# A change to a kernel

A Trainium2 kernel in raw Bass. Each change is traced through the code before it is run; then its result is given, and at the end why.

## The inputs

From the reference program:

~~~python
kernel_name = 'mk_conv_attn_hybrid_d2_conv_nchw256_r2_8e67aa'
~~~

The reference program's inputs, by name, type and shape:

~~~text
x: float32 [2, 128, 32, 32]
L0_conv_gn_weight: float32 [128]
L0_conv_gn_bias: float32 [128]
L0_conv_qkv_weight: float32 [384, 128]
L0_conv_out_weight: float32 [128, 128]
L0_conv_out_bias: float32 [128]
L1_attn_Wk: float32 [128, 128]
L1_attn_bk: float32 [128]
L1_attn_Wq: float32 [128, 128]
L1_attn_bq: float32 [128]
L1_attn_Wv: float32 [128, 128]
L1_attn_bv: float32 [128]
L1_attn_Wr: float32 [128, 128]
L1_attn_br: float32 [128]
L1_ffn_Wr: float32 [128, 8]
L1_ffn_br: float32 [8]
L1_ffn_ln_g: float32 [8, 128]
L1_ffn_ln_b: float32 [8, 128]
L1_ffn_W1: float32 [8, 128, 512]
L1_ffn_b1: float32 [8, 512]
L1_ffn_W2: float32 [8, 512, 128]
L1_ffn_b2: float32 [8, 128]
~~~

## The kernel

This version passes the check below. Parts that the changes do not touch are left out, as marked.

~~~python
import concourse.bass as bass
from concourse import mybir
from contextlib import ExitStack
from math import sqrt
def build_program(nc, x, gn_weight, gn_bias, qkv_weight, out_weight, out_bias, Wk, bk, Wq, bq, Wv, bv, Wr, br,
                  router_w, router_b, ln_g, ln_b, W1, b1, W2, b2, out):
    f32, f32r = mybir.dt.float32, mybir.dt.float32r
    i32, u32 = mybir.dt.int32, mybir.dt.uint32
    ALU, ACT, AX = mybir.AluOpType, mybir.ActivationFunctionType, mybir.AxisListType.X
    B, C, H_, W_ = x.shape
    L = H_ * W_
    P = 128
    J = L // P
    HALF = 512
    HEADS0, HD = 4, 32
    PAIRS = HEADS0 // 2
    UNITS = B * PAIRS
    QT, KT = L // P, L // P
    STEPS = 2 * KT
    SCORE_SCALE = 1.0 / sqrt(C)
    HEADS1, HK = 8, 16
    E, D, HID = W1.shape
# ... lines 23 to 31 stand in the diff
    with ctx:
        base = nc.sbuf_base
        room = [0]
        ctx.enter_context(nc.sbuf_tensor("slab", [P, 208 * 1024 - 512], mybir.dt.uint8))
        start = (base + 31) // 32 * 32
        def at(name, shape, dt, offset):
            size = 4
            for n in shape[1:]:
                size *= n
            return nc.alloc_sbuf_tensor_at(name, list(shape), dt, offset=start + offset), offset + size
        def sb(name, shape, dt=f32):
            t, end = at(name, shape, dt, room[0])
            room[0] = (end + 31) // 32 * 32
            return t
        def sem(name):
            return ctx.enter_context(nc.semaphore(name))
        w1 = sb("w1", [P, E, HID])
        bias1 = sb("bias1", [P, E, HID])
        w2 = sb("w2", [P, E, HC, D])
        bias2 = sb("bias2", [P, E, D])
        wT = sb("wT", [P, 8, P])
        vcol = sb("vcol", [P, 5 + 2 * E])
# ... lines 54 to 56 left out
        ident = sb("ident", [P, P])
        ones = sb("ones", [P, P])
# ... lines 59 to 67 left out
        t2 = sb("t2", [P, B, J, P])
# ... lines 69 to 72 left out
        wrow = attn[:, 0, :].rearrange("p (j c) -> p j c", j=8)
# ... lines 74 to 78 left out
        Qs = sb("Qs", [P, B, HEADS0, L], f32r)
        Ks = sb("Ks", [P, B, HEADS0, L], f32r)
# ... lines 81 to 90 left out
        XR, o = at("XR", [P, 2, P], f32, stack_at)
        XTT, o = at("XTT", [P, 2, P], f32, o)
        H1, o = at("H1", [P, 2, HID], f32, o)
# ... lines 94 to 101 stand in the diff
        gtmp = sb("gtmp", [P, B, 4])
        ve = sb("ve", [P, 2 + 3 * B, J])
# ... lines 104 to 113 stand in the diff
        qst = sb("qst", [P, J, HEADS1, 3])
        lg = sb("lg", [P, J, E])
# ... lines 116 to 119 left out
        wts = sb("wts", [P, B, J, 2])
# ... lines 121 to 126 left out
        tab = sb("tab", [1, B, TILES], i32)
        assert start + room[0] <= nc.sbuf_usable_end
        ps = ctx.enter_context(nc.psum_tensor("ps", [P, 8 * HALF], f32))
        def bank(i, n=1):
            return ps[:, i * HALF:(i + n) * HALF]
        ld_x = [sem(f"ld_x{b}") for b in range(B)]
# ... lines 133 to 142 stand in the diff
        dve_chain, pool_chain, act_chain = sem("dve_chain"), sem("pool_chain"), sem("act_chain")
# ... lines 144 to 150 stand in the diff
        qkv_ready, hi_ready, qk_split, v_sb = sem("qkv_ready"), sem("hi_ready"), sem("qk_split"), sem("v_sb")
        slot_ready, slot_used = sem("slot_ready"), sem("slot_used")
        mhl_ready, mrow_ready = sem("mhl_ready"), sem("mrow_ready")
        st_ready, exp_done, pv_done, o_used = sem("st_ready"), sem("exp_done"), sem("pv_done"), sem("o_used")
        proj_ready, t_sb, F_ready = sem("proj_ready"), sem("t_sb"), sem("F_ready")
        keys_ready, kneg_ready, ek_ready = sem("keys_ready"), sem("kneg_ready"), sem("ek_ready")
        qv_ready, qv_sb = sem("qv_ready"), sem("qv_sb")
        ekT_ready, ekT_sb = sem("ekT_ready"), sem("ekT_sb")
        qsub_ready, qexp_ready, qn_ready = sem("qsub_ready"), sem("qexp_ready"), sem("qn_ready")
        ctx_ready, ct_sb, m1_ready, m1_sb = sem("ctx_ready"), sem("ct_sb"), sem("m1_ready"), sem("m1_sb")
        qT_ready, qT_sb, att_ready, n2_ready = sem("qT_ready"), sem("qT_sb"), sem("att_ready"), sem("n2_ready")
        n2T_ready, n2T_sb, lg_ready = sem("n2T_ready"), sem("n2T_sb"), sem("lg_ready")
        lsub_ready, lexp_ready = sem("lsub_ready"), sem("lexp_ready")
        mask_ready, cum_ready, slots_ready, tab_ready = sem("mask_ready"), sem("cum_ready"), sem("slots_ready"), sem("tab_ready")
        x2_ready = sem("x2_ready")
        xT_ready, xT_sb, h_ready, h_sb = sem("xT_ready"), sem("xT_sb"), sem("h_ready"), sem("h_sb")
        g_ready, gT_ready, gT_sb = sem("g_ready"), sem("gT_ready"), sem("gT_sb")
        y_ready, y_sb = sem("y_ready"), sem("y_sb")
        mix_ready, outT_ready, out_sb = sem("mix_ready"), sem("outT_ready"), sem("out_sb")
        def head(u, hd):
            return 2 * (u % PAIRS) + hd
# ... lines 172 to 183 stand in the diff
                for s in range(LOOP_FROM, LOOP_FROM + 2):
                    step(s, turn)
            for s in range(LOOP_TO, LAST):
                step(s, 0)
        def is_tile(t):
            return 0 <= t < TILES
        block = ctx.enter_context(nc.Block())
# ... lines 191 to 199 stand in the diff
                rows += 1
# ... lines 201 to 210 stand in the diff
                sp.wait_ge(qk_split, 2 * b + 2)
                for hd in range(2):
                    n = head(u, hd)
                    rows = slice(n * HD, (n + 1) * HD)
                    for st, parts in ((Qs, (q_hi, q_hi, q_lo)), (Ks, (k_hi, k_lo, k_hi))):
# ... lines 216 to 238 stand in the diff
                    t = s + 2 * turn
                    if is_tile(s):
                        p = parity(b, s)
# ... lines 242 to 264 stand in the diff
            def link(ins):
                chain[0] += 1
                ins.then_inc(pool_chain, 1)
                pool.wait_ge(pool_chain, chain[0])
# ... lines 269 to 281 left out
            def rsqrt(i):
                n = 1 if i < B else J
                pool.wait_ge(var_ready, i + 1)
                nc.gpsimd.tensor_tensor(rstd[:, i, 0:n], ve[:, i, 0:n], minus_half[:, 0:n], ALU.pow).then_inc(rstd_ready, 1)
# ... lines 286 to 304 left out
            def scatter(b):
                pool.wait_ge(slots_ready, b + 1)
                pool.wait_ge(x2_ready, b + 1)
                for j in range(J):
                    for w in range(2):
                        pool.indirect_dma_start(xs[b][:, :], bass.IndirectOffsetOnAxis(ap=slots[:, b, w, j:j + 1], axis=0),
                                                X2[:, b, j, :], None).then_inc(scattered[b], 16)
# ... lines 312 to 340 stand in the diff
                                 ACT.Copy).then_inc(wT_sb, 1)
            def split(b):
# ... lines 343 to 346 left out
                nc.scalar.activation(q_hi[:, :], bank(4, 2), ACT.Copy, scale=SCORE_SCALE).then_inc(hi_ready, 1)
                act.wait_ge(qkv_ready, 3 * b + 2)
                nc.scalar.activation(k_hi[:, :], bank(6, 2), ACT.Copy).then_inc(hi_ready, 1)
                act.wait_ge(qkv_ready, 3 * b + 3)
                nc.scalar.activation(vT[:, b, :, :].rearrange("p t c -> p (t c)"), bank(2, 2), ACT.Copy).then_inc(v_sb, 1)
            def exps(u, step):
                s = u * STEPS + step
                act.wait_ge(st_ready, s + 1)
                if s >= 3:
                    act.wait_ge(pv_done, s - 2)
                nc.scalar.activation(probs[:, s % 3, :], bank(2 + 2 * (s % 2), 2), ACT.Exp).then_inc(exp_done, 1)
# ... lines 358 to 364 left out
            def a_keyT(b):
                act.wait_ge(ekT_ready, b + 1)
                nc.scalar.activation(xn[:, 1, :], bank(0, 2), ACT.Copy).then_inc(ekT_sb, 1)
            def a_query_exp(b):
# ... lines 369 to 371 left out
            def a_queryT(b):
                act.wait_ge(qT_ready, b + 1)
                nc.scalar.activation(QT_sb[:, :], bank(0, 2), ACT.Copy).then_inc(qT_sb, 1)
            def a_tokenT(b):
                act.wait_ge(n2T_ready, b + 1)
                nc.scalar.activation(QT_sb[:, :], bank(0, 2), ACT.Copy).then_inc(n2T_sb, 1)
# ... lines 378 to 392 stand in the diff
                    if is_tile(s):
                        p = parity(b, s)
                        act.wait_ge(h_sb, n + 1)
                        if TILES * b + s >= 2:
                            act.wait_ge(gT_ready, n - 1)
                        nc.scalar.activation(G[:, p, :], H1[:, p, :], ACT.Gelu).then_inc(g_ready, 1)
                    if is_tile(s - 1):
                        p = parity(b, s - 1)
# ... lines 401 to 417 stand in the diff
            pe.wait_ge(ld_vec, 16 * 7)
            n = 5 + 2 * E
            nc.tensor.transpose(ps[:, 2 * HALF:2 * HALF + n], vrow, ident[0:n, 0:n]).then_inc(vcol_ready, 1)
            pe.wait_ge(ld_wqkv, 16 * HEADS0)
            pe.wait_ge(ld_w, 16 * 5)
# ... lines 423 to 425 left out
            def group_stats(b):
                for i in range(2):
# ... lines 428 to 431 left out
                    src = gmv[:, b, 0:1] if i == 0 else gtmp[:, b, 1:2]
                    nc.tensor.matmul(ps[:, HALF + 2 * b + i:HALF + 2 * b + i + 1], gmat[:, :], src,
                                     start=True, stop=True).then_inc(gn_out, 1)
            def qkv(b):
# ... lines 436 to 446 left out
                    pe.wait_ge(v_sb, b)
                for t in range(KT):
# ... lines 449 to 478 stand in the diff
                    pe.wait_ge(v_sb, B)
                    pe.wait_ge(qk_split, 2 * B)
                    pe.wait_ge(ones_in, 16)
                for hd in range(2):
                    n = head(u, hd)
                    last = nc.tensor.matmul(bank(2 + 2 * (s % 2) + hd), Ks[0:STACK, b, n, kt * P:(kt + 1) * P],
                                            Qs[0:STACK, b, n, qh * HALF:(qh + 1) * HALF], start=True, stop=True)
                last.then_inc(st_ready, 1)
            def values(u, step):
                s = u * STEPS + step
                b, qh, kt = u // PAIRS, step // KT, step % KT
                o = 2 * u + qh
                pe.wait_ge(exp_done, s + 1)
                if kt == 0 and o >= 2:
                    pe.wait_ge(o_used, o - 1)
                for i in range(4):
                    n = head(u, i % 2)
                    w = vT[:, b, kt, n * HD:(n + 1) * HD] if i < 2 else ones[:, 0:HD]
                    last = nc.tensor.matmul(bank(6 + o % 2)[i * HD:(i + 1) * HD, :], w,
                                            probs[:, s % 3, (i % 2) * HALF:(i % 2 + 1) * HALF],
                                            start=kt == 0, stop=kt == KT - 1)
                last.then_inc(pv_done, 1)
            def t_project(b):
                pe.wait_ge(o_used, 4 * b + 4)
                pe.wait_ge(resid_ready, b + 1)
# ... lines 504 to 510 stand in the diff
                    last = nc.tensor.matmul(o, X[:, b, j::J], ident[:, :], start=False, stop=True)
                last.then_inc(proj_ready, 1)
            def t_keys(b):
# ... lines 514 to 518 left out
            def t_query_value(b):
# ... lines 520 to 550 left out
            def t_tokenT(b):
# ... lines 552 to 555 left out
            def t_logits(b):
# ... lines 557 to 561 left out
            def t_counts(b):
                pe.wait_ge(mask_ready, b + 1)
                m = mask[:, :, :].rearrange("p e j -> p (e j)")
# ... lines 565 to 658 stand in the diff
            def link(ins):
                chain[0] += 1
                ins.then_inc(dve_chain, 1)
                dve.wait_ge(dve_chain, chain[0])
            dve.wait_ge(vcol_ready, 1)
            nc.vector.tensor_copy(vcol[:, :], ps[:, 2 * HALF:2 * HALF + 5 + 2 * E]).then_inc(vcol_sb, 1)
# ... lines 665 to 689 left out
            def split(b):
                dve.wait_ge(hi_ready, 2 * b + 1)
                nc.vector.scalar_tensor_tensor(q_lo[:, :], bank(4, 2), SCORE_SCALE, q_hi[:, :].bitcast(f32), ALU.mult,
# ... lines 693 to 702 stand in the diff
                dve.wait_ge(slot_used, g)
                link(nc.vector.tensor_reduce(negm[:, :, :], pm[:, :, :, :], AX, ALU.max, negate=True))
                link(nc.vector.tensor_copy(mhl[:, :, 0, :], negm[:, :, :]))
# ... lines 706 to 716 stand in the diff
                dve.wait_ge(pv_done, u * STEPS + (qh + 1) * KT)
                if o:
                    dve.wait_ge(o_used, o)
                link(nc.vector.reciprocal(rec[:, :], bank(6 + o % 2)[64:128, :]))
                nc.vector.tensor_tensor(attn[64 * pair:64 * pair + 64, b, qh * HALF:(qh + 1) * HALF],
                                        bank(6 + o % 2)[0:64, :], rec[:, :], ALU.mult).then_inc(o_used, 1)
# ... lines 723 to 760 left out
            def v_context(b):
                dve.wait_ge(ctx_ready, b + 1)
                nc.vector.tensor_tensor(CT, ps[:, 0:P], bmask[:, :], ALU.mult).then_inc(ct_sb, 1)
# ... lines 764 to 766 left out
                nc.vector.tensor_scalar_mul(M1, ps[:, HALF:HALF + P], ksum[:, 1:2]).then_inc(m1_sb, 1)
            def v_attend(b):
                dve.wait_ge(att_ready, b + 1)
                t = t2[:, b, :, :].rearrange("p j c -> p (j c)")
                link(nc.vector.scalar_tensor_tensor(t, bank(0, 2), br_c, t, ALU.add, ALU.add))
# ... lines 772 to 778 stand in the diff
                def spread(i):
                    return lst2[:, :, i].unsqueeze(2).broadcast_to([P, J, E])
# ... lines 781 to 797 left out
                for w in range(2):
                    last = nc.vector.tensor_tensor(hot[:, w, :, :], iota_e[:, :].unsqueeze(2).broadcast_to([P, E, J]),
# ... lines 800 to 805 stand in the diff
                                                  seg[:, :, :].rearrange("p e j -> p (e j)"),
                                                  tot.rearrange("p e j -> p (e j)"), 0.0, ALU.mult, ALU.add))
# ... lines 808 to 820 left out
                nc.vector.tensor_copy(slots[:, b, :, :], slotf[:, :, :]).then_inc(slots_ready, 1)
                link(nc.vector.tensor_tensor(cmp, t_iota[:, :, :],
# ... lines 823 to 868 stand in the diff
                    n = TILES * b + s + 2 * turn
# ... lines 870 to 913 stand in the diff
_OUT = ((2, 128, 32, 32), 'float32')
# ... lines 915 to 930 left out
~~~

## The check

Each version is built for the chip and then run in the instruction-level simulator with its race detector on. The run must end, and the outputs must be finite and agree with the reference within bounds. A version can fail by a data race, a semaphore race, a deadlock, NaN or inf, wrong values, a read of memory that it has not written, or a refusal by the build. The simulator fills memory that was never written with NaN and refuses most reads of bytes that still belong to an earlier tile. The race detector takes semaphore waits and drains, with what follows from them, as order. Queue order serves between TensorE's matmuls and transposes, except in the row-tile case below; on another engine it does not order a compute instruction's write after an earlier compute instruction's read, whatever the distance. It also counts as data races, when nothing orders them, two engines on one PSUM bank and 32-partition quadrant, reads included; two matmuls from different row tiles of one tiling mode into one bank and quadrant; and two Pool instructions in which different Q7 cores both read or both write the same 16 partitions, the cores being counted from each operand's start partition. A wait on an engine's compute instruction covers its earlier compute instructions. Most reads of SBUF or PSUM bytes last written under another tensor's name are refused, padding included.

## Change 1, to the kernel above

~~~diff
--- before.py
+++ after.py
@@ -23,9 +23,13 @@
     HC = HID // P
     TILES = (2 * L + E * (P - 1)) // P
     EPS = 1e-5
+    STORE_LAG = 5
+    GROUPS = J // 2
     SPLIT = 3 * HD
     STACK = SPLIT + 2
-    RING = 2 * 2 * QT + 1
+    QH = QT // 2
+    RING = 2 * 2 * QH + 1
+    SLOTS = 2 * UNITS * RING
     xs = [nc.dram_tensor(f"expert_in_{b}", (TILES * P, D), f32).ap() for b in range(B)]
     ys = [nc.dram_tensor(f"expert_out_{b}", (TILES * P, D), f32).ap() for b in range(B)]
     ctx = ExitStack()
@@ -94,8 +98,8 @@
         G, o = at("G", [P, 2, HID], f32, o)
         GT, o = at("GT", [P, 2, HC, P], f32, o)
         Y, o = at("Y", [P, 2, D], f32, o)
-        YG, o = at("YG", [P, 2 * J, D], f32, o)
-        OUT, o = at("OUT", [P, L], f32, o)
+        YG, o = at("YG", [P, B, 2 * J, D], f32, o)
+        OUT, o = at("OUT", [P, B, L], f32, o)
         assert o <= stack_at + 2 * B * HEADS0 * L * 4
         gst = sb("gst", [P, B, 2, 6])
         gmv = sb("gmv", [P, B, 2])
@@ -104,10 +108,10 @@
         rstd = sb("rstd", [P, 2 + 3 * B, J])
         lst = sb("lst", [P, J, 6])
         lmv = sb("lmv", [P, J, 2])
-        pm = sb("pm", [P, 2, QT, 2])
-        negm = sb("negm", [P, 2, QT])
-        mhl = sb("mhl", [P, 2, 2, QT], f32r)
-        mrow = sb("mrow", [4 * QT, P], f32r)
+        pm = sb("pm", [P, 2, QH, 2])
+        negm = sb("negm", [P, 2, QH])
+        mhl = sb("mhl", [P, 2, 2, QH], f32r)
+        mrow = sb("mrow", [4 * QH, P], f32r)
         rec = sb("rec", [64, HALF])
         kneg = sb("kneg", [P, 2])
         ksum = sb("ksum", [P, 2])
@@ -133,10 +137,10 @@
         ld_wqkv, ld_w, ld_vec, ld_rows = sem("ld_wqkv"), sem("ld_w"), sem("ld_vec"), sem("ld_rows")
         ld_w1, ld_b1, ld_w2, ld_b2 = sem("ld_w1"), sem("ld_b1"), sem("ld_w2"), sem("ld_b2")
         stack_in = [sem(f"stack_in{u}") for u in range(UNITS)]
-        mrow_in = [sem(f"mrow_in{u}") for u in range(UNITS)]
+        mrow_in = [sem(f"mrow_in{u}_{h}") for u in range(UNITS) for h in range(2)]
         ones_in, xs_zeroed = sem("ones_in"), sem("xs_zeroed")
         scattered = [sem(f"scattered{b}") for b in range(B)]
-        gathered = [sem(f"gathered{b}") for b in range(B)]
+        gathered = [[sem(f"gathered{b}_{g}") for g in range(J // 2)] for b in range(B)]
         x_in = [sem("x_in_even"), sem("x_in_odd")]
         y_out = [sem("y_out_even"), sem("y_out_odd")]
         stored = sem("stored")
@@ -144,7 +148,7 @@
         ident_ready, consts_ready = sem("ident_ready"), sem("consts_ready")
         wT_ready, wT_sb = sem("wT_ready"), sem("wT_sb")
         vcol_ready, vcol_sb = sem("vcol_ready"), sem("vcol_sb")
-        bias_ready, bias_done, w1_scaled = sem("bias_ready"), sem("bias_done"), sem("w1_scaled")
+        bias_done, bias_added, w1_scaled = sem("bias_done"), sem("bias_added"), sem("w1_scaled")
         gn_in, gn_out = sem("gn_in"), sem("gn_out")
         var_ready, rstd_ready = sem("var_ready"), sem("rstd_ready")
         xn_ready, resid_ready = sem("xn_ready"), sem("resid_ready")
@@ -172,12 +176,25 @@
         LOOP_FROM, TURNS = 4, (TILES - 5) // 2
         LOOP_TO = LOOP_FROM + 2 * TURNS
         LAST = TILES + 2
+        def slots_by(s):
+            return min(SLOTS, RING + -(-(SLOTS - RING) * s // (2 * STEPS)))
+        BIAS_AT = {2 * STEPS + i: (2 * i, 2 * i + 1) for i in range(E // 2)}
+        LAYER1_AT = {2 * STEPS + 4: "project", 42: "keys", 44: "query_value", 47: "keyT", 49: "context",
+                     51: "queryT", 53: "attend", 61: "tokenT", 63: "logits"}
+        LAYER1_AT_TILE = {0: "project", 3: "keys", 5: "query_value", 7: "keyT", 9: "context", 11: "queryT",
+                          12: "attend", 17: "tokenT", 19: "logits", 21: "counts"}
         def parity(b, t):
             return (TILES * b + t) % 2
         def earlier(b, t, p):
             n = TILES * b + t
             return (n + 1 - p) // 2
-        def expert_steps(engine, b, step):
+        def expert_steps(engine, b, step, layer1):
+            if b == 0:
+                for s in range(LAST):
+                    step(s, 0)
+                    for part in layer1.get(LAYER1_AT_TILE.get(s), []):
+                        part(1)
+                return
             for s in range(LOOP_FROM):
                 step(s, 0)
             with engine.Fori(0, TURNS) as turn:
@@ -191,9 +208,6 @@
         @block.sync
         def _(sp):
             sp.dma_start(X[:, 0, :], x[0].rearrange("c h w -> c (h w)")).then_inc(ld_x[0], 16)
-            for n in range(HEADS0):
-                src = qkv_weight[n * SPLIT:(n + 1) * SPLIT, :].rearrange("(s i) c -> i s c", s=3)
-                sp.dma_start(wrow[n * HD:(n + 1) * HD, 0:3, :], src).then_inc(ld_wqkv, 16)
             rows = 0
             for v in (gn_weight, gn_bias, out_bias, bk, br):
                 sp.dma_start(vrow[rows:rows + 1, :], v.rearrange("(a c) -> a c", a=1)).then_inc(ld_vec, 16)
@@ -201,10 +215,10 @@
             for v in (ln_g, ln_b):
                 sp.dma_start(vrow[rows:rows + E, :], v).then_inc(ld_vec, 16)
                 rows += E
-            for n, w in enumerate((out_weight, Wq, Wv, Wk, Wr)):
-                sp.dma_start(wrow[:, 3 + n, :], w).then_inc(ld_w, 16)
             sp.dma_start(X[:, 1, :], x[1].rearrange("c h w -> c (h w)")).then_inc(ld_x[1], 16)
-            sp.dma_start(w1[:, :, :], W1.rearrange("e d h -> d e h")).then_inc(ld_w1, 16)
+            sp.wait_ge(consts_ready, 1)
+            sp.dma_start(Ks[SPLIT:STACK, :, :, :].bitcast(f32).rearrange("s b n (t q) -> s (b n t) q", q=P),
+                         ones[:, :]).then_inc(ones_in, 16)
             def stacks(u):
                 b = u // PAIRS
                 sp.wait_ge(hi_ready, 2 * b + 2)
@@ -216,23 +230,29 @@
                         for r, part in enumerate(parts):
                             sp.dma_start(st[r * HD:(r + 1) * HD, b, n, :].bitcast(f32),
                                          part[rows, :].bitcast(f32)).then_inc(stack_in[u], 16)
-            def max_rows(u):
-                b = u // PAIRS
-                sp.wait_ge(mrow_ready, u + 1)
+            def max_rows(u, qh):
+                b, k = u // PAIRS, 2 * u + qh
+                sp.wait_ge(mrow_ready, k + 1)
                 for hd in range(2):
-                    sp.dma_start(Qs[SPLIT:STACK, b, head(u, hd), :].bitcast(f32).rearrange("s (t q) -> s t q", t=QT),
-                                 mrow[hd * 2 * QT:(hd + 1) * 2 * QT, :].bitcast(f32)).then_inc(mrow_in[u], 16)
-            sp.wait_ge(consts_ready, 1)
-            sp.dma_start(Ks[SPLIT:STACK, :, :, :].bitcast(f32).rearrange("s b n (t q) -> s (b n t) q", q=P),
-                         ones[:, :]).then_inc(ones_in, 16)
+                    dst = Qs[SPLIT:STACK, b, head(u, hd), qh * HALF:(qh + 1) * HALF]
+                    sp.dma_start(dst.bitcast(f32).rearrange("s (t q) -> s t q", t=QH),
+                                 mrow[hd * 2 * QH:(hd + 1) * 2 * QH, :].bitcast(f32)).then_inc(mrow_in[k], 16)
             stacks(0)
             stacks(1)
+            max_rows(0, 0)
             stacks(2)
             stacks(3)
+            sp.dma_start(w1[:, :, :], W1.rearrange("e d h -> d e h")).then_inc(ld_w1, 16)
+            max_rows(0, 1)
+            sp.dma_start(bias1[:, :, :].rearrange("p e h -> p (e h)"),
+                         b1.rearrange("(a e) h -> a (e h)", a=1).broadcast_to([P, E * HID])).then_inc(ld_b1, 16)
+            max_rows(1, 0)
             for e in range(E):
                 sp.dma_start(w2[:, e, :, :], W2[e].rearrange("(c p) d -> p c d", p=P)).then_inc(ld_w2, 16)
-            for u in range(UNITS):
-                max_rows(u)
+            sp.dma_start(bias2[:, :, :].rearrange("p e h -> p (e h)"),
+                         b2.rearrange("(a e) h -> a (e h)", a=1).broadcast_to([P, E * D])).then_inc(ld_b2, 16)
+            for k in range(3, 2 * UNITS):
+                max_rows(k // 2, k % 2)
             def expert_io(b):
                 sp.wait_ge(scattered[b], 16 * 2 * J)
                 def step(s, turn):
@@ -242,23 +262,24 @@
                         if TILES * b + s >= 2:
                             sp.wait_ge(xT_ready, TILES * b - 1 + t)
                         sp.dma_start(XR[:, p, :], xs[b][bass.ts(t, P), :]).then_inc(x_in[p], 16)
-                    if is_tile(s - 3):
-                        p = parity(b, s - 3)
-                        sp.wait_ge(y_sb, TILES * b + t - 2)
-                        sp.dma_start(ys[b][bass.ts(t - 3, P), :], Y[:, p, :]).then_inc(y_out[p], 16)
-                for s in range(3):
+                    if is_tile(s - STORE_LAG):
+                        p = parity(b, s - STORE_LAG)
+                        sp.wait_ge(y_sb, TILES * b + t - STORE_LAG + 1)
+                        sp.dma_start(ys[b][bass.ts(t - STORE_LAG, P), :], Y[:, p, :]).then_inc(y_out[p], 16)
+                turns = (TILES - STORE_LAG) // 2
+                for s in range(STORE_LAG):
                     step(s, 0)
-                with sp.Fori(0, (TILES - 3) // 2) as turn:
-                    for s in (3, 4):
+                with sp.Fori(0, turns) as turn:
+                    for s in range(STORE_LAG, STORE_LAG + 2):
                         step(s, turn)
-                for s in range(3 + 2 * ((TILES - 3) // 2), TILES + 3):
+                for s in range(STORE_LAG + 2 * turns, TILES + STORE_LAG):
                     step(s, 0)
             for b in range(B):
                 expert_io(b)
             for b in range(B):
-                sp.wait_ge(out_sb, b + 1)
-                sp.dma_start(out[b].rearrange("c h w -> c (h w)"), OUT[:, :]).then_inc(stored, 16)
-                sp.wait_ge(stored, 16 * (b + 1))
+                sp.wait_ge(out_sb, GROUPS * (b + 1))
+                sp.dma_start(out[b].rearrange("c h w -> c (h w)"), OUT[:, b, :]).then_inc(stored, 16)
+            sp.wait_ge(stored, 16 * B)
         @block.gpsimd
         def _(pool):
             chain = [0]
@@ -312,29 +333,35 @@
             def gather(b):
                 for p in range(2):
                     pool.wait_ge(y_out[p], 16 * earlier(b, TILES, p))
-                if b:
-                    pool.wait_ge(mix_ready, b)
                 for j in range(J):
                     for w in range(2):
-                        pool.indirect_dma_start(YG[:, 2 * j + w, :], None, ys[b][:, :],
+                        pool.indirect_dma_start(YG[:, b, 2 * j + w, :], None, ys[b][:, :],
                                                 bass.IndirectOffsetOnAxis(ap=slots[:, b, w, j:j + 1], axis=0)
-                                                ).then_inc(gathered[b], 16)
-            for b in range(B):
-                for i in range(3):
-                    rsqrt(B + 3 * b + i)
-                scatter(b)
+                                                ).then_inc(gathered[b][j // 2], 16)
+            pool.wait_ge(bias_done, E)
+            for e in range(E):
+                last = nc.gpsimd.tensor_scalar(w1[:, e, :], w1[:, e, :], vcol[:, 5 + e:6 + e], None, ALU.mult)
+            last.then_inc(w1_scaled, 1)
+            pool.wait_ge(w1_scaled, 1)
+            for i in range(3):
+                rsqrt(B + i)
+            scatter(0)
+            for i in range(3):
+                rsqrt(B + 3 + i)
+            scatter(1)
             for b in range(B):
                 gather(b)
         @block.scalar
         def _(act):
+            for n in range(HEADS0):
+                src = qkv_weight[n * SPLIT:(n + 1) * SPLIT, :].rearrange("(s i) c -> i s c", s=3)
+                act.dma_start(wrow[n * HD:(n + 1) * HD, 0:3, :], src).then_inc(ld_wqkv, 16)
+            for n, w in enumerate((out_weight, Wq, Wv, Wk, Wr)):
+                act.dma_start(wrow[:, 3 + n, :], w).then_inc(ld_w, 16)
             act.dma_start(bqv[:, 0, :], bq.rearrange("(a c) -> a c", a=1).broadcast_to([P, P])).then_inc(ld_rows, 16)
             act.dma_start(bqv[:, 1, :], bv.rearrange("(a c) -> a c", a=1).broadcast_to([P, P])).then_inc(ld_rows, 16)
             act.dma_start(rb[:, :], router_b.rearrange("(a c) -> a c", a=1).broadcast_to([P, E])).then_inc(ld_rows, 16)
             act.dma_start(rw[:, :], router_w).then_inc(ld_rows, 16)
-            act.dma_start(bias1[:, :, :].rearrange("p e h -> p (e h)"),
-                          b1.rearrange("(a e) h -> a (e h)", a=1).broadcast_to([P, E * HID])).then_inc(ld_b1, 16)
-            act.dma_start(bias2[:, :, :].rearrange("p e h -> p (e h)"),
-                          b2.rearrange("(a e) h -> a (e h)", a=1).broadcast_to([P, E * D])).then_inc(ld_b2, 16)
             act.wait_ge(wT_ready, 1)
             nc.scalar.activation(wT[:, 0:4, :], ps[:, 0:4 * P].rearrange("p (j c) -> p j c", j=4), ACT.Copy)
             nc.scalar.activation(wT[:, 4:8, :], ps[:, 4 * P:8 * P].rearrange("p (j c) -> p j c", j=4),
@@ -378,15 +405,15 @@
             def a_route(b):
                 act.wait_ge(lsub_ready, b + 1)
                 nc.scalar.activation(lg[:, :, :], lg[:, :, :], ACT.Exp).then_inc(lexp_ready, 1)
-            layer1 = [a_tokens, a_key_exp, a_keyT, a_query_exp, a_queryT, a_tokenT, a_route]
+            layer1 = {"project": [a_tokens], "keys": [a_key_exp], "keyT": [a_keyT, a_query_exp], "queryT": [a_queryT],
+                      "tokenT": [a_tokenT], "logits": [a_route]}
             split(0)
             split(1)
-            for u in range(UNITS):
-                for step in range(STEPS):
-                    exps(u, step)
-            for b in range(B):
-                for part in layer1:
-                    part(b)
+            for s in range(UNITS * STEPS):
+                exps(s // STEPS, s % STEPS)
+                if s in LAYER1_AT:
+                    for part in layer1.get(LAYER1_AT[s], []):
+                        part(0)
             def experts(b):
                 def step(s, turn):
                     n = TILES * b + s + 2 * turn
@@ -401,17 +428,19 @@
                         act.wait_ge(gT_ready, n)
                         if TILES * b + s >= 3:
                             act.wait_ge(y_ready, n - 2)
-                        nc.scalar.activation(GT[:, p, :, :].rearrange("p c t -> p (c t)"), bank(3 + p),
+                        nc.scalar.activation(GT[:, p, :, :].rearrange("p c t -> p (c t)"), bank(4 + p),
                                              ACT.Copy).then_inc(gT_sb, 1)
-                expert_steps(act, b, step)
+                expert_steps(act, b, step, layer1)
             for b in range(B):
                 experts(b)
             for b in range(B):
-                act.wait_ge(outT_ready, b + 1)
-                if b:
-                    act.wait_ge(stored, 16 * b)
-                v = OUT[:, :].rearrange("c (d j) -> c d j", j=J)
-                nc.scalar.activation(v, ps[:, 0:L].rearrange("c (j d) -> c d j", j=J), ACT.Copy).then_inc(out_sb, 1)
+                v = OUT[:, b, :].rearrange("c (d j) -> c d j", j=J)
+                for g in range(GROUPS):
+                    k = GROUPS * b + g
+                    act.wait_ge(outT_ready, k + 1)
+                    nc.scalar.activation(v[:, :, 2 * g:2 * g + 2],
+                                         bank(k % 2)[:, 0:2 * P].rearrange("c (j d) -> c d j", j=2),
+                                         ACT.Copy).then_inc(out_sb, 1)
         @block.tensor
         def _(pe):
             pe.wait_ge(ident_ready, 1)
@@ -449,30 +478,31 @@
                     last = nc.tensor.matmul(ps[:, 2 * HALF + t * P:2 * HALF + (t + 1) * P],
                                             xn[:, b, t * P:(t + 1) * P], wT[:, 2, :], start=True, stop=True)
                 last.then_inc(qkv_ready, 1)
-            def max_slot(u, i):
-                g = u * RING + i
+            def max_slot(g):
+                k, i = g // RING, g % RING
+                u, qh = k // 2, k % 2
                 b = u // PAIRS
-                if i == 0:
+                if i == 0 and qh == 0:
                     pe.wait_ge(stack_in[u], 16 * 12)
                 if g >= 2:
                     pe.wait_ge(slot_used, g - 1)
                 elif g == 1:
                     pe.wait_ge(var_ready, B)
                 if i < RING - 1:
-                    hd, t, h = i // (2 * QT), (i // 2) % QT, i % 2
+                    hd, t, h = i // (2 * QH), QH * qh + (i // 2) % QH, i % 2
                     n = head(u, hd)
                     last = nc.tensor.matmul(bank(g % 2), Qs[0:SPLIT, b, n, t * P:(t + 1) * P],
                                             Ks[0:SPLIT, b, n, h * HALF:(h + 1) * HALF], start=True, stop=True)
                 else:
-                    pe.wait_ge(mhl_ready, u + 1)
-                    last = nc.tensor.transpose(ps[0:4 * QT, (g % 2) * HALF:(g % 2) * HALF + P],
+                    pe.wait_ge(mhl_ready, k + 1)
+                    last = nc.tensor.transpose(ps[0:4 * QH, (g % 2) * HALF:(g % 2) * HALF + P],
                                                mhl[:, :, :, :].bitcast(f32).rearrange("p h s t -> p (h s t)"), ident[:, :])
                 last.then_inc(slot_ready, 1)
             def scores(u, step):
                 s = u * STEPS + step
                 b, qh, kt = u // PAIRS, step // KT, step % KT
-                if step == 0:
-                    pe.wait_ge(mrow_in[u], 16 * 2)
+                if kt == 0:
+                    pe.wait_ge(mrow_in[2 * u + qh], 16 * 2)
                 if s >= 2:
                     pe.wait_ge(exp_done, s - 1)
                 else:
@@ -504,7 +534,7 @@
                 if b:
                     pe.wait_ge(slots_ready, b)
                 else:
-                    pe.wait_ge(slot_used, UNITS * RING)
+                    pe.wait_ge(bias_added, E)
                 for j in range(J):
                     o = ps[:, j * P:(j + 1) * P]
                     nc.tensor.matmul(o, attn[:, b, j::J], wT[:, 3, :], start=True, stop=False)
@@ -565,94 +595,99 @@
                 nc.tensor.matmul(ps[:, HALF:HALF + E * J], upper[:, :], m, start=True, stop=True)
                 nc.tensor.matmul(ps[:, HALF + E * J:HALF + 2 * E * J], ones[:, :], m, start=True,
                                  stop=True).then_inc(cum_ready, 1)
-            layer1 = [t_project, t_keys, t_query_value, t_keyT, t_context, t_queryT, t_attend, t_tokenT, t_logits, t_counts]
-            def expert_bias():
-                pe.wait_ge(ld_w1, 16)
-                for e in range(E):
-                    pe.wait_ge(bias_ready, e + 1)
-                    nc.tensor.matmul(bank(e % 2 + 6), H1[:, e % 2, 0:P], w1[:, e, :], start=True,
-                                     stop=True).then_inc(bias_done, 1)
+            layer1 = {"project": [t_project], "keys": [t_keys], "query_value": [t_query_value], "keyT": [t_keyT],
+                      "context": [t_context], "queryT": [t_queryT], "attend": [t_attend], "tokenT": [t_tokenT],
+                      "logits": [t_logits], "counts": [t_counts]}
+            def expert_bias(e):
+                if e == 0:
+                    pe.wait_ge(ld_w1, 16)
+                    pe.wait_ge(slot_used, SLOTS)
+                if e >= 2:
+                    pe.wait_ge(bias_added, e - 1)
+                nc.tensor.matmul(bank(e % 2), vcol[:, 5 + E + e:6 + E + e].broadcast_to([P, P]), w1[:, e, :], start=True,
+                                 stop=True).then_inc(bias_done, 1)
             group_stats(0)
             qkv(0)
             group_stats(1)
             qkv(1)
-            for i in range(RING):
-                max_slot(0, i)
-            for u in range(UNITS):
-                scores(u, 0)
-                for step in range(STEPS):
-                    if step + 1 < STEPS:
-                        scores(u, step + 1)
-                    if u + 1 < UNITS:
-                        for i in range(2 * step, 2 * step + 2):
-                            max_slot(u + 1, i)
-                    values(u, step)
-                if u + 1 < UNITS:
-                    max_slot(u + 1, RING - 1)
-            for b in range(B):
-                pe.wait_ge(consts_ready, 2)
-                if b == 0:
-                    pe.wait_ge(ld_rows, 16 * 4)
-                for part in layer1:
-                    part(b)
-            pe.wait_ge(o_used, 2 * UNITS)
-            expert_bias()
+            for g in range(slots_by(0)):
+                max_slot(g)
+            scores(0, 0)
+            for s in range(UNITS * STEPS):
+                if s + 1 < UNITS * STEPS:
+                    scores((s + 1) // STEPS, (s + 1) % STEPS)
+                for g in range(slots_by(s), slots_by(s + 1)):
+                    max_slot(g)
+                for e in BIAS_AT.get(s, ()):
+                    expert_bias(e)
+                if s in LAYER1_AT:
+                    if s == min(LAYER1_AT):
+                        pe.wait_ge(consts_ready, 2)
+                        pe.wait_ge(ld_rows, 16 * 4)
+                    for part in layer1[LAYER1_AT[s]]:
+                        part(0)
+                values(s // STEPS, s % STEPS)
+            t_counts(0)
             def experts(b):
                 def x_transpose(s, turn):
                     p = parity(b, s)
                     n = TILES * b + s + 2 * turn
                     pe.wait_ge(x_in[p], 16 * (earlier(b, s, p) + 1 + turn))
                     if b == 0 and s == 0:
-                        pe.wait_ge(slots_ready, B)
-                    if TILES * b + s >= 2:
-                        pe.wait_ge(xT_sb, n - 1)
-                    nc.tensor.transpose(ps[:, p * P:(p + 1) * P], XR[:, p, :], ident[:, :]).then_inc(xT_ready, 1)
+                        pe.wait_ge(o_used, 2 * UNITS)
+                    if s >= 4:
+                        pe.wait_ge(y_sb, n - 3)
+                    elif b and s < 2:
+                        pe.wait_ge(y_sb, n - 1)
+                    nc.tensor.transpose(bank(6 + p)[:, P:2 * P], XR[:, p, :], ident[:, :]).then_inc(xT_ready, 1)
+                expert_of = {}
+                def load_expert(s, turn):
+                    if s not in expert_of or not isinstance(turn, int):
+                        expert_of[s] = pe.value_load(tab[0:1, b, bass.ds(s + 2 * turn, 1)], min_val=0, max_val=E - 1)
+                    return expert_of[s]
                 def step(s, turn):
                     n = TILES * b + s + 2 * turn
                     if s == 0:
                         x_transpose(0, 0)
                     if is_tile(s):
                         p = parity(b, s)
-                        e = pe.value_load(tab[0:1, b, bass.ds(s + 2 * turn, 1)], min_val=0, max_val=E - 1)
+                        e = load_expert(s, turn)
                         pe.wait_ge(xT_sb, n + 1)
-                        if TILES * b + s >= 2:
-                            pe.wait_ge(h_sb, n - 1)
-                        nc.tensor.matmul(bank(1 + p), XTT[:, p, :], w1[:, e, :], start=True, stop=True).then_inc(h_ready, 1)
+                        nc.tensor.matmul(bank(2 + p), XTT[:, p, :], w1[:, e, :], start=True, stop=True).then_inc(h_ready, 1)
                     if is_tile(s - 1):
                         p = parity(b, s - 1)
                         pe.wait_ge(g_ready, n)
-                        if TILES * b + s >= 3:
-                            pe.wait_ge(gT_sb, n - 2)
                         for c in range(HC):
-                            last = nc.tensor.transpose(ps[:, (3 + p) * HALF + c * P:(3 + p) * HALF + (c + 1) * P],
-                                                       G[:, p, c * P:(c + 1) * P], ident[:, :])
+                            last = nc.tensor.transpose(bank(4 + p)[:, c * P:(c + 1) * P], G[:, p, c * P:(c + 1) * P],
+                                                       ident[:, :])
                         last.then_inc(gT_ready, 1)
                     if is_tile(s + 1):
                         x_transpose(s + 1, turn)
                     if is_tile(s - 2):
                         p = parity(b, s - 2)
-                        e = pe.value_load(tab[0:1, b, bass.ds(s - 2 + 2 * turn, 1)], min_val=0, max_val=E - 1)
+                        e = load_expert(s - 2, turn)
                         pe.wait_ge(gT_sb, n - 1)
-                        if TILES * b + s >= 4:
-                            pe.wait_ge(y_sb, n - 3)
                         for c in range(HC):
-                            last = nc.tensor.matmul(ps[:, (5 + p) * HALF:(5 + p) * HALF + D], GT[:, p, c, :],
-                                                    w2[:, e, c, :], start=c == 0, stop=c == HC - 1)
+                            last = nc.tensor.matmul(bank(6 + p)[:, 0:D], GT[:, p, c, :], w2[:, e, c, :], start=c == 0,
+                                                    stop=c == HC - 1)
                         last.then_inc(y_ready, 1)
                 if b == 0:
                     pe.wait_ge(w1_scaled, 1)
                     pe.wait_ge(ld_w2, 16 * E)
                 pe.wait_ge(tab_ready, b + 1)
-                expert_steps(pe, b, step)
+                expert_steps(pe, b, step, layer1)
             for b in range(B):
                 experts(b)
+            pe.wait_ge(slots_ready, B)
             for b in range(B):
-                pe.wait_ge(mix_ready, b + 1)
-                if b:
-                    pe.wait_ge(out_sb, b)
-                for j in range(J):
-                    last = nc.tensor.transpose(ps[:, j * P:(j + 1) * P], t2[:, b, j, :], ident[:, :])
-                last.then_inc(outT_ready, 1)
+                for g in range(GROUPS):
+                    k = GROUPS * b + g
+                    pe.wait_ge(mix_ready, k + 1)
+                    if k >= 2:
+                        pe.wait_ge(out_sb, k - 1)
+                    for j in range(2):
+                        last = nc.tensor.transpose(bank(k % 2)[:, j * P:(j + 1) * P], t2[:, b, 2 * g + j, :], ident[:, :])
+                    last.then_inc(outT_ready, 1)
         @block.vector
         def _(dve):
             chain = [0]
@@ -693,10 +728,10 @@
                                                ALU.subtract).then_inc(qk_split, 1)
                 dve.wait_ge(hi_ready, 2 * b + 2)
                 nc.vector.tensor_tensor(k_lo[:, :], bank(6, 2), k_hi[:, :].bitcast(f32), ALU.subtract).then_inc(qk_split, 1)
-            def max_slot(u, i):
-                g = u * RING + i
+            def max_slot(g):
+                k, i = g // RING, g % RING
                 if i < RING - 1:
-                    hd, t, h = i // (2 * QT), (i // 2) % QT, i % 2
+                    hd, t, h = i // (2 * QH), (i // 2) % QH, i % 2
                     dve.wait_ge(slot_ready, g + 1)
                     nc.vector.tensor_reduce(pm[:, hd, t, h:h + 1], bank(g % 2), AX, ALU.max).then_inc(slot_used, 1)
                     return
@@ -706,11 +741,11 @@
                 nc.vector.tensor_tensor(mhl[:, :, 1, :], negm[:, :, :], mhl[:, :, 0, :].bitcast(f32),
                                         ALU.subtract).then_inc(mhl_ready, 1)
                 dve.wait_ge(slot_ready, g + 1)
-                if u:
-                    dve.wait_ge(mrow_in[u - 1], 16 * 2)
-                nc.vector.tensor_copy(mrow[:, :], ps[0:4 * QT, (g % 2) * HALF:(g % 2) * HALF + P]).then_inc(mrow_ready, 1)
-                dve.wait_ge(mrow_ready, u + 1)
-                nc.vector.nop().then_inc(slot_used, 1)
+                if k:
+                    dve.wait_ge(mrow_in[k - 1], 16 * 2)
+                nc.vector.tensor_copy(mrow[:, :], ps[0:4 * QH, (g % 2) * HALF:(g % 2) * HALF + P]).then_inc(mrow_ready, 1)
+                dve.wait_ge(mrow_ready, k + 1)
+                dve.sem_inc(slot_used, 1)
             def normalise(u, qh):
                 o = 2 * u + qh
                 b, pair = u // PAIRS, u % PAIRS
@@ -772,7 +807,7 @@
                 layer_norm(t2[:, b, :, :], F, B + 3 * b + 1, n2_ready)
                 dve.wait_ge(n2_ready, b + 1)
                 layer_norm(F, X2[:, b, :, :], B + 3 * b + 2, x2_ready)
-            def v_route(b):
+            def v_gates(b):
                 dve.wait_ge(lg_ready, b + 1)
                 link(nc.vector.tensor_tensor(lg[:, :, :], ps[:, 0:J * E].rearrange("p (j e) -> p j e", j=J),
                                              rb[:, :].unsqueeze(1).broadcast_to([P, J, E]), ALU.add))
@@ -800,6 +835,7 @@
                                                    topf[:, :, w].unsqueeze(1).broadcast_to([P, E, J]), ALU.is_equal)
                 link(last)
                 nc.vector.tensor_tensor(mask[:, :, :], hot[:, 0, :, :], hot[:, 1, :, :], ALU.add).then_inc(mask_ready, 1)
+            def v_slots(b):
                 dve.wait_ge(cum_ready, b + 1)
                 link(nc.vector.tensor_copy(tot.rearrange("p e j -> p (e j)"), ps[:, HALF + E * J:HALF + 2 * E * J]))
                 link(nc.vector.tensor_tensor_scan(incl.rearrange("p e j -> p (e j)"),
@@ -823,46 +859,35 @@
                                              cnt[0:1, 1, :].unsqueeze(1).broadcast_to([1, TILES, E]), ALU.is_ge))
                 link(nc.vector.tensor_reduce(tabf[:, :], cmp, AX, ALU.add))
                 nc.vector.tensor_scalar_min(tab[0:1, b, :], tabf[:, :], float(E - 1)).then_inc(tab_ready, 1)
-            layer1 = [v_tokens, v_key_max, v_query_value, v_query_softmax, v_context, v_attend, v_route]
-            def expert_weights():
-                dve.wait_ge(o_used, 2 * UNITS)
-                dve.wait_ge(ld_b1, 16)
-                for e in range(E):
-                    if e >= 2:
-                        dve.wait_ge(bias_done, e - 1)
-                    col = vcol[:, 5 + E + e:6 + E + e]
-                    nc.vector.tensor_scalar(H1[:, e % 2, 0:P], ones[:, :], col, None, ALU.mult).then_inc(bias_ready, 1)
-                    if e >= 1:
-                        dve.wait_ge(bias_done, e)
-                        nc.vector.tensor_tensor(bias1[:, e - 1, :], bias1[:, e - 1, :], bank((e - 1) % 2 + 6), ALU.add)
-                dve.wait_ge(bias_done, E)
-                nc.vector.tensor_tensor(bias1[:, E - 1, :], bias1[:, E - 1, :], bank((E - 1) % 2 + 6), ALU.add)
-                for e in range(E):
-                    last = nc.vector.tensor_scalar_mul(w1[:, e, :], w1[:, e, :], vcol[:, 5 + e:6 + e])
-                last.then_inc(w1_scaled, 1)
-                dve.wait_ge(w1_scaled, 1)
+            layer1 = {"project": [v_tokens], "keys": [v_key_max], "query_value": [v_query_value],
+                      "keyT": [v_query_softmax], "context": [v_context], "attend": [v_attend], "logits": [v_gates],
+                      "counts": [v_slots]}
+            def expert_bias(e):
+                if e == 0:
+                    dve.wait_ge(ld_b1, 16)
+                dve.wait_ge(bias_done, e + 1)
+                nc.vector.tensor_tensor(bias1[:, e, :], bias1[:, e, :], bank(e % 2), ALU.add).then_inc(bias_added, 1)
             group_norm(0)
             split(0)
             group_norm(1)
             split(1)
-            dve.wait_ge(consts_ready, 2)
-            for i in range(RING):
-                max_slot(0, i)
-            for u in range(UNITS):
-                for step in range(STEPS):
-                    if u + 1 < UNITS:
-                        for i in range(2 * step, 2 * step + 2):
-                            max_slot(u + 1, i)
-                    if step == KT + 1:
-                        normalise(u, 0)
-                if u + 1 < UNITS:
-                    max_slot(u + 1, RING - 1)
-                normalise(u, 1)
-            dve.wait_ge(ld_rows, 16 * 4)
-            for b in range(B):
-                for part in layer1:
-                    part(b)
-            expert_weights()
+            for g in range(slots_by(0)):
+                max_slot(g)
+            for s in range(UNITS * STEPS):
+                for g in range(slots_by(s), slots_by(s + 1)):
+                    max_slot(g)
+                if s % KT == 1 and s > KT:
+                    normalise((s // KT - 1) // 2, (s // KT - 1) % 2)
+                for e in BIAS_AT.get(s, ()):
+                    expert_bias(e)
+                if s in LAYER1_AT:
+                    if s == min(LAYER1_AT):
+                        dve.wait_ge(ld_rows, 16 * 4)
+                        dve.wait_ge(consts_ready, 2)
+                    for part in layer1.get(LAYER1_AT[s], []):
+                        part(0)
+            normalise(UNITS - 1, 1)
+            v_slots(0)
             def experts(b):
                 def x_copy(s, turn):
                     p = parity(b, s)
@@ -870,44 +895,50 @@
                     dve.wait_ge(xT_ready, n + 1)
                     if TILES * b + s >= 2:
                         dve.wait_ge(h_ready, n - 1)
-                    nc.vector.tensor_copy(XTT[:, p, :], ps[:, p * P:(p + 1) * P]).then_inc(xT_sb, 1)
+                    nc.vector.tensor_copy(XTT[:, p, :], bank(6 + p)[:, P:2 * P]).then_inc(xT_sb, 1)
+                expert_of = {}
+                def load_expert(s, turn):
+                    if s not in expert_of or not isinstance(turn, int):
+                        expert_of[s] = dve.value_load(tab[0:1, b, bass.ds(s + 2 * turn, 1)], min_val=0, max_val=E - 1)
+                    return expert_of[s]
                 def step(s, turn):
                     n = TILES * b + s + 2 * turn
                     if s == 0:
                         x_copy(0, 0)
                     if is_tile(s):
                         p = parity(b, s)
-                        e = dve.value_load(tab[0:1, b, bass.ds(s + 2 * turn, 1)], min_val=0, max_val=E - 1)
+                        e = load_expert(s, turn)
                         dve.wait_ge(h_ready, n + 1)
                         if TILES * b + s >= 2:
                             dve.wait_ge(g_ready, n - 1)
-                        nc.vector.tensor_tensor(H1[:, p, :], bank(1 + p), bias1[:, e, :], ALU.add).then_inc(h_sb, 1)
+                        nc.vector.tensor_tensor(H1[:, p, :], bank(2 + p), bias1[:, e, :], ALU.add).then_inc(h_sb, 1)
                     if is_tile(s + 1):
                         x_copy(s + 1, turn)
                     if is_tile(s - 2):
                         p = parity(b, s - 2)
-                        e = dve.value_load(tab[0:1, b, bass.ds(s - 2 + 2 * turn, 1)], min_val=0, max_val=E - 1)
+                        e = load_expert(s - 2, turn)
                         dve.wait_ge(y_ready, n - 1)
                         before = earlier(b, s - 2, p)
                         if before:
                             dve.wait_ge(y_out[p], 16 * (before + turn))
-                        nc.vector.tensor_tensor(Y[:, p, :], ps[:, (5 + p) * HALF:(5 + p) * HALF + D], bias2[:, e, :],
+                        nc.vector.tensor_tensor(Y[:, p, :], bank(6 + p)[:, 0:D], bias2[:, e, :],
                                                 ALU.add).then_inc(y_sb, 1)
                 dve.wait_ge(tab_ready, b + 1)
-                expert_steps(dve, b, step)
+                expert_steps(dve, b, step, layer1)
             dve.wait_ge(ld_b2, 16)
             for b in range(B):
                 experts(b)
             for b in range(B):
-                dve.wait_ge(gathered[b], 16 * 2 * J)
-                for w in range(2):
-                    for j in range(J):
-                        t = t2[:, b, j, :]
-                        last = nc.vector.scalar_tensor_tensor(t, YG[:, 2 * j + w, :], wts[:, b, j, w:w + 1], t, ALU.mult,
-                                                              ALU.add)
-                    if w == 0:
-                        link(last)
-                last.then_inc(mix_ready, 1)
+                for g in range(GROUPS):
+                    dve.wait_ge(gathered[b][g], 16 * 4)
+                    for w in range(2):
+                        for j in (2 * g, 2 * g + 1):
+                            t = t2[:, b, j, :]
+                            last = nc.vector.scalar_tensor_tensor(t, YG[:, b, 2 * j + w, :], wts[:, b, j, w:w + 1], t,
+                                                                  ALU.mult, ALU.add)
+                        if w == 0:
+                            link(last)
+                    last.then_inc(mix_ready, 1)
 _INS = ['x', 'L0_conv_gn_weight', 'L0_conv_gn_bias', 'L0_conv_qkv_weight', 'L0_conv_out_weight', 'L0_conv_out_bias',
         'L1_attn_Wk', 'L1_attn_bk', 'L1_attn_Wq', 'L1_attn_bq', 'L1_attn_Wv', 'L1_attn_bv', 'L1_attn_Wr', 'L1_attn_br',
         'L1_ffn_Wr', 'L1_ffn_br', 'L1_ffn_ln_g', 'L1_ffn_ln_b', 'L1_ffn_W1', 'L1_ffn_b1', 'L1_ffn_W2', 'L1_ffn_b2']
~~~

### Trace

1. The hunks in order.
 - Constants: RING becomes 17 per half unit, SLOTS 136, STORE_LAG 5, GROUPS 4.
 - YG and OUT gain a B axis. pm, negm, mhl and mrow are halved.
 - Semaphores: mrow_in per half, gathered per group; bias_added replaces bias_ready.
 - Schedule tables are added, and expert_steps unrolls b = 0 with layer 1 of b = 1 inside it.
 - SP: loads move, max_rows works per half, stores lag by 5.
 - Pool: scales w1, gathers per batch.
 - ACT: takes the weight loads, interleaves layer 1, GT reads banks 4/5.
 - PE: interleaves slots, bias and layer 1. Expert banks become h 2/3, gT 4/5, x and y sharing 6/7; several waits go.
 - DVE: mirrors this, with mixing per group.

2. Space. Taking E = 8, HID = 512, D = 128 (HID from one-bank matmuls), the overlay is 1024 + 1024 + 3*4096 + 1024 + 16384 + 8192 = 39936 bytes. The assert allows 65536. The other tensors shrink, so this closes.

3. Could `scores` wait for a row that is never made? Scores for s = 8k are issued in PE iteration 8k-1, after slots_by(8k-1) slots, and need 17(k+1). With slots_by(s) = 17 + ceil(119s/32), k = 1 gives 44 against 34, k = 2 gives 73 against 51, and k = 7 (s = 55) gives 136 against 136. DVE meets the same counts in the same order. SP's `max_rows(0, 0)` follows only stacks 0 and 1, and the later stacks need only the early splits. No cycle.

4. Ring ends. `dve.wait_ge(mrow_in[k - 1], 16 * 2)` protects mrow. The transpose reads mhl, and `slot_ready, g + 1` is awaited before the next ring rewrites it. mrow has 16 rows, 8 per head, matching dst `s t q` with t = 4. `dve.sem_inc(slot_used, 1)` follows a wait on mrow_ready, so slot_used reaches 136 = SLOTS. Closed.

5. Bias and w1. `vcol[...].broadcast_to([P, P])` as stationary gives the sum over p of vcol[p]*w1[p,h] on every row. PE waits `slot_used, SLOTS` before using banks 0/1; e = 2 waits bias_added 1 and e = 3 waits 2. Pool waits `bias_done, E` before overwriting w1, and PE waits w1_scaled before the expert matmuls. vcol's write is ordered through slot_used from DVE. Pool touches SBUF only.

6. Layer 1 of b = 0 during attention. Project at s = 36 needs o_used 4; normalise of o = 3 is in DVE iteration 33 and needs pv_done 32. DVE at 49 normalises o = 5, needing values(47), issued before PE's context at 49. ACT runs exps(s) before each layer part, so values(s) is not held by that part. The banks of some left-out helpers are not printed; no guess is made. Printed ones use 0/1. Counts come after the loop, and v_slots(0) after the last normalise, so the scatter and the XR overlay follow every Qs/Ks read.

7. Stores. SP stores tile n-2 at its step n+3, after a load that needs the transpose of tile n+1, which needs y_sb only through tile n-3. DVE's y of tile n waits for that store. No cycle.

8. Banks 6/7, call T = TILES. At PE step s, x(s+1) goes to bank 6+(s+1)%2 and y(s-2) to bank 6+s%2 (b = 0). Does PE overwrite y before DVE has read it? The transposition of x(s+1) carries `pe.wait_ge(y_sb, n - 3)`: at s = 9, tile 10, y_sb 7 covers y(6), the last user of that bank. Then y(8) at step 10 is covered by the wait `xT_sb, n + 1` for tile 10. The middle is sound. At the batch change, s < 2 waits `y_sb, n - 1`, which is sound too.

9. The tail. The removed lines `if TILES * b + s >= 4: pe.wait_ge(y_sb, n - 3)` stood before the y matmuls. In the middle the x transposition two tiles on replaces them. At s = T there is no x(T): y(T-2) overwrites y(T-4). PE still waits `g_ready, n` = T; that Gelu waited for h_sb T, and DVE's h add of tile T-1 comes after y(T-4), read in DVE step T-2. This one is closed indirectly.

10. Step s = T+1. `is_tile(s)`, `is_tile(s - 1)` and `is_tile(s + 1)` are all false. Only y(T-1) runs, after `pe.wait_ge(gT_sb, n - 1)` = T, into `bank(6 + p)[:, 0:D]`, the same columns as y(T-3). DVE reads y(T-3) in its step T-1, after the h add of tile T-1, so h_sb T does not cover it. Does gT_sb T? ACT's copy of GT(T-1) waits gT_ready T and y_ready T-2, both PE increments, and its own Gelu waited h_sb T. None carries y_sb T-2.

11. Other routes from that read. y_sb goes to SP's store, then y_out, back to DVE and to Pool. PE does not wait on x_in in this step. In b = 0 with T = 23, counts at step 21 waits mask_ready from DVE step 19, before step T-1 = 22. The expert index for T-1 is cached, with no wait. In b = 1 there is no layer 1 at all. So DVE's read of y(20) and PE's write of y(22), bank 6+p, are unordered. DVE's read may also be held by `y_out`, so the delay is real.

12. The Trainium skill's PSUM page says two engines on one bank and quadrant are not arbitrated and must be guarded by semaphore; here the guard of the last tile is gone.

13. The final part: `slots_ready, B` protects banks 0/1; outT k >= 2 waits `out_sb, k - 1`; gathered per group is 16*4 for four DMAs. Sound.

14. Weighing: the loops and counts close, but the unguarded y(T-1) write against the y(T-3) read lacks an order on every schedule, in both batches. The forecast is a PSUM data race.

Verdict before the run: it fails with a data race (chance of passing: 7 in 100).

### Result

The version failed with a data race.

~~~text
PsumBankConflict: PSUM bank conflict (core 0): PE WRITE(ps) and the earlier DVE READ(ps) both use PSUM bank 6, partitions 0-31, and nothing orders them: the earlier instruction is DVE instruction #548 and engine PE is only synchronized with DVE instructions through #547.
Prior Instruction I-5273 : DVE TensorTensor out=[dt.float32@Y_88_set:[[256, 128], [1, 128]]] in=[dt.float32@ps_set+3072:[[4096, 128], [1, 128]], dt.float32@bias2_52_set:R[DVE_tmp_5278][[1024, 128], [1, 128]]] op=AluOpType.add  update:S[y_sb]++1
Current Instruction I-3285 :  PE Matmult out=[dt.float32@ps_set+3072:[[4096, 128], [1, 128]]] in=[dt.float32@w2_51_set:R[PE_tmp_3283][[4096, 128], [1, 128]], dt.float32@GT_87_set:[[1024, 128], [1, 128]]] start_tensor_calc=True stop_tensor_calc=False tile_size=(128, 128) tile_position=(0, 0) 
~~~

## Trying a fix

Steps 10 and 11 found this fault. DVE #548 is the bank 6 read of y(20) that raises y_sb to 21; the PE Matmult I-3285 opens y(22) at step 24. The PE's knowledge ends at DVE #547, and gT_sb supplies nothing later.

~~~diff
--- before.py
+++ after.py
@@ -668,4 +668,6 @@
                         e = load_expert(s - 2, turn)
                         pe.wait_ge(gT_sb, n - 1)
+                        if s >= TILES:
+                            pe.wait_ge(y_sb, n - 3)
                         for c in range(HC):
                             last = nc.tensor.matmul(bank(6 + p)[:, 0:D], GT[:, p, c, :], w2[:, e, c, :], start=c == 0,
~~~

At s = 24 in batch 0 the wait is y_sb 21, which is the read of y(20); in batch 1 it is 44, for bank 7. Both tail steps are unrolled, so n is plain. No cycle arises: that DVE read needs y_ready already raised and an older store, and SP has no load left there. Banks 2 to 5 recount as ordered. Batch 1 and the output tail have not yet been run, which is the remaining risk. Chance of passing: 87 in 100.

The patched version passed the check.

The run confirms that ordering the last Y matmul after y_sb 21 in batch 0, and after y_sb 44 in batch 1, suffices under the check; the patched version was not run on a chip. The patch cures the fault. At s = TILES its wait is redundant, since step 9's route already orders y(19) first. Nothing of the change is given up: the shared banks and the dropped waits in earlier steps stay. The recount of banks 2 to 5 was not tested alone.

## Why change 1 failed

The rule that decides the case comes from the Trainium skill's PSUM page: two engines on one bank and quadrant need an order between them. Before the change, `if TILES * b + s >= 4:` with `pe.wait_ge(y_sb, n - 3)` protected these lines.

A chip can be harmed: the skill says a TensorE write at the same time as a VectorE read of that bank and quadrant raises `PSUM_COLLISION` and the read mostly gets wrong data, and the matmul also overwrites the columns being read.

The trace in hindsight. Steps 9 and 10 decided it, and both hold: the tail is covered indirectly at s = T and not at s = T+1.

Step 2's sum rested on HID = 512 and D = 128 (E does not enter it), which the printed shapes fix: the full-bank copy into GT gives HC = 4, and the load of W1 into `w1` gives D = P. Step 11's T = 23 rested on E = 8, which the printed input list fixes: `L1_ffn_W1` is [8, 128, 512] and the kernel takes `E, D, HID = W1.shape`. The message agrees with all three: Y's stride 256 = 2 * 128 gives D = 128, bias2's 1024 = 8 * 128 gives E = 8, and w2's 4096 = 8 * 4 * 128 gives HC = 4, so HID = 512. Then (2048 + 8 * 127) // 128 = 23.

Step 6 left the banks of unprinted helpers open; the patched version supports them in the simulator only. Step 14's batch 1 race follows from the code, but no run showed it: there y(22) falls in bank 7. Steps 1 to 14 never tested the removed `h_sb` and `gT_sb` waits.

To carry over. When a wait in a software pipeline is replaced by one attached to a later tile's work, run the drain steps where that later tile no longer exists, and check which reads the remaining semaphores really cover.
